# A change to a kernel

A Trainium2 kernel in raw Bass. Each change is traced through the code before it is run; then its result is given, and at the end why.

## The inputs

The reference program's inputs, by name, type and shape:

~~~text
L0_attn_x: float32 [16, 256, 128]
L0_attn_W1: float32 [128, 128]
L0_attn_b1: float32 [128]
L0_attn_W2: float32 [128, 128]
L0_attn_b2: float32 [128]
L0_attn_Wg: float32 [3072, 128]
L0_attn_bg: float32 [3072]
L0_attn_Wo: float32 [128, 1024]
L0_attn_bo: float32 [128]
L0_ffn_keys: float32 [16, 128]
L0_ffn_w1: float32 [16, 512, 128]
L0_ffn_b1: float32 [16, 512]
L0_ffn_w2: float32 [16, 128, 512]
L0_ffn_b2: float32 [16, 128]
L0_ffn_rw: float32 [16, 128]
L0_ffn_rb: float32 [16]
L1_attn_Wq: float32 [128, 128]
L1_attn_Wk: float32 [128, 128]
L1_attn_Wv: float32 [128, 128]
L1_attn_Wo: float32 [128, 128]
L1_attn_bo: float32 [128]
L1_attn_Aq: float32 [16, 128]
L1_attn_Bq: float32 [128, 16]
L1_attn_Ak: float32 [16, 128]
L1_attn_Bk: float32 [128, 16]
L1_attn_Av: float32 [16, 128]
L1_attn_Bv: float32 [128, 16]
L1_attn_Ao: float32 [16, 128]
L1_attn_Bo: float32 [128, 16]
L1_ffn_wf: float32 [128, 128]
L1_ffn_uf: float32 [128, 128]
L1_ffn_bf: float32 [128]
L1_ffn_wi: float32 [128, 128]
L1_ffn_ui: float32 [128, 128]
L1_ffn_bi: float32 [128]
L1_ffn_wc: float32 [128, 128]
L1_ffn_uc: float32 [128, 128]
L1_ffn_bc: float32 [128]
L1_ffn_wo: float32 [128, 128]
L1_ffn_uo: float32 [128, 128]
L1_ffn_bo: float32 [128]
L1_ffn_in_c: float32 [128]
~~~

## The kernel

This version passes the check below. Parts that the changes do not touch are left out, as marked.

~~~python
import concourse.bass as bass
from concourse import mybir
from contextlib import ExitStack
DT = mybir.dt
fp32, bf16, i32, u32 = DT.float32, DT.bfloat16, DT.int32, DT.uint32
ACT = mybir.ActivationFunctionType
ALU = mybir.AluOpType
B, N, D = 16, 256, 128
TOK = B * N
TT = N // 128
H, DH = 16, 64
PAIRS = H // 2
# ... lines 13 to 16 left out
H1, DH1 = 16, 8
SCALE1 = DH1 ** -0.5
RANK, LORA = 16, 1.0 / 16
NPART = 3
MROW = 64
NMAX = NPART * H // 2
# ... lines 23 to 40 left out
class Tally:
    FULL = 3
    def __init__(self, offsets):
        self.offsets = offsets
    def before(self, b, k=0):
        if not isinstance(b, int):
            n = len(self.offsets)
            return n * b + (self.before(self.FULL) - n * self.FULL + k)
        takes_place = [(c, n, any(0 <= c + o < B for o in offs)) for c in range(-3, b + 1) for n, offs in enumerate(self.offsets)]
        return sum(t for c, n, t in takes_place if (c, n) < (b, k))
# ... lines 51 to 74 left out
def build(nc, t, out):
    ctx = ExitStack()
    with ctx:
        def sb(name, shape, dt=fp32, c=ctx):
            return c.enter_context(nc.sbuf_tensor(name, shape, dt))
        def sem(name):
            return ctx.enter_context(nc.semaphore(name))
        psum = ctx.enter_context(nc.psum_tensor("psum", [128, 8 * 512], fp32))
        bank = [psum[:, i * 512:(i + 1) * 512] for i in range(8)]
        ident = sb("ident", [128, 128])
        x_all = sb("x_all", [128, B * TT, D])
# ... lines 86 to 166 left out
        cwqk = sb("cwqk", [128, 2, D])
# ... lines 168 to 171 left out
        gcol = sb("gcol", [128, 4])
# ... lines 173 to 176 left out
        qst = [sb("qst0", [128, H, N], bf16), sb("qst1", [128, H, N], bf16),
               spare[:, 2 * B * N:2 * B * N + H * N // 2].bitcast(bf16).rearrange("q (h n) -> q h n", h=H)]
        kst = [sb("kst0", [128, H, N], bf16), sb("kst1", [128, H, N], bf16),
               spare[:, 2 * B * N + H * N // 2:2 * B * N + H * N].bitcast(bf16).rearrange("q (h n) -> q h n", h=H)]
        shift = qst[0][:, :, :].rearrange("q h n -> q (h n)").bitcast(fp32).rearrange("q (n e) -> q n e", e=E)
        v32 = sb("v32", [128, 3, TT, H, 32])
        xo_all = spare[:, 0:B * N].rearrange("q (t d) -> q t d", d=D)
        pc = spare[:, B * N:2 * B * N].rearrange("q (s h j n) -> q s h j n", s=4, h=2, j=TT)
        c2 = sb("c2", [128, N])
# ... lines 186 to 197 left out
        acc, res2 = sums[:, 0:TT, :], sums[:, TT:2 * TT, :]
        x2c = sb("x2c", [128, TT, D])
        x2T = sb("x2T", [128, 3, N])
        parts = sb("parts", [128, NPART, 2 * N], bf16)
# ... lines 202 to 207 stand in the diff
        otok = sb("otok", [128, TT, D])
        oT = sb("oT", [128, N])
        x3c = sb("x3c", [128, TT, D])
        x3T = sb("x3T", [128, N])
        tf = sb("tf", [128, N])
        ti = sb("ti", [128, N])
        tg = sb("tg", [128, N])
# ... lines 215 to 223 left out
        TI, DN = [bank[4], bank[7]], [bank[5], bank[6]]
        S0, S1, PTA, PTB, OTB, J, Y, M = bank
# ... lines 226 to 228 left out
        plan_d = nc.dram_tensor("plan_d", (128, 4), i32, kind="Internal").ap()
        names = """w_in xT_in0 xT_in1 xT_in2 xT_in3 wg_in rest_in x_in wall_in cst cst2 went_on hA_mm hA_act hB_mm h_ready
            qk_mm q_ev k_ev v_mm v_ev hv_ready
            scores shifted_ready exps rinv_ready pn_ready pt_mm ptA_ev ptB_ev pv_mm ot_ev wo_mm yT_ev
# ... lines 233 to 239 stand in the diff
        def pair(b, p, off=0):
            return 8 * b + (p + off)
        def is_pair(b, p, off):
            return 0 <= 8 * b + p + off < 8 * B if isinstance(b, int) else True
        def is_batch(b, off):
            return 0 <= b + off < B if isinstance(b, int) else True
        def need(eng, name, n):
            if not isinstance(n, int) or n > 0:
                eng.wait_ge(s[name], n)
        def need_alone(eng, name, n):
            if not isinstance(n, int) or n > 0:
                eng.wait_ge(s[name], n)
                eng.sem_inc(s["went_on"], 1)
        GROUPS = B // 4
        def group(c):
            return [x[:, 8 * c:8 * c + 8, :].rearrange("q (k i) d -> q k i d", i=TT) for x in (xo_all, x_all)]
        def per_batch(v):
            return v[:, :, :].rearrange("q (o i) d -> q o i d", o=1).to_broadcast([128, 4, TT, D])
        def has(b, off):
# ... lines 259 to 277 stand in the diff
            return 0 <= 4 * i + p + off < NT if isinstance(i, int) else True
        def pad(eng, e):
            at = eng.value_load(pad_at[0:1, e:e + 1], min_val=0, max_val=DUMMY) if e < E else DUMMY
            eng.dma_start(xs[bass.ds(at, GT), :], zrow[:, :]).then_inc(s["pad_in"], 16)
# ... lines 282 to 284 left out
        def _(sp):
            def load(dst, src, signal):
                dst = dst[:, :, :] if len(dst.shape) == 3 else dst[:, :]
                sp.dma_start(dst, t[src]).then_inc(s[signal], 16)
            for dst, src in ((w1, "w1T"), (w2, "w2T"), (cols, "colsA")):
                load(dst, src, "w_in")
            for c in range(4):
                sp.dma_start(hT[:, c * (TOK // 4):(c + 1) * (TOK // 4)], t["xT"][:, c * (TOK // 4):(c + 1) * (TOK // 4)]).then_inc(s[f"xT_in{c}"], 16)
            load(wg, "wgT", "wg_in")
            for dst, src in ((ident, "ident"), (bv, "bvB"), (keysT, "keysT"), (rwT, "rwT"), (rconst, "rbB"), (wo, "woT")):
                load(dst, src, "rest_in")
            sp.dma_start(x_all[:, :, :], t["x"].rearrange("(n p) d -> p n d", p=128)).then_inc(s["x_in"], 16)
            load(wall[:, :, 0:WA + FC * D + 1], "wall", "wall_in")
            sp.wait_ge(s["plan_ready"], 1)
            sp.dma_start(plan_d, plan2[:, :, :].rearrange("q k c -> q (k c)")).then_inc(s["plan_out"], 16)
            sp.wait_ge(s["zrow_ready"], 1)
            for e in range(3):
                pad(sp, e)
            sp.wait_ge(s["plan_out"], 16)
            sp.dma_start(plan[:, :], plan_d.rearrange("(o t) c -> o (t c)", o=1)).then_inc(s["plan_in"], 16)
            for e in range(3, E // 2):
                pad(sp, e)
            sp.wait_ge(s["plan_in"], 16)
            sp.wait_ge(s["pad_in"], 16 * (E + 1))
            sp.wait_ge(s["a_done"], 4)
            def row_of(n):
                at = 2 * n + 1
                src = plan[0:1, at:at + 1] if isinstance(n, int) else plan[0:1, bass.ds(at, 1)]
                return sp.value_load(src, min_val=0, max_val=DUMMY)
            def load_rows(n, buf):
                need_alone(sp, "tin_mm", n - 3)
                sp.dma_start(xg[:, buf, :], xs[bass.ds(row_of(n), GT), :]).then_inc(s[f"xg_in{buf}"], 16)
            def store_rows(n, buf):
                need_alone(sp, "yrow_ready", n + 2)
                need_alone(sp, "ys_out", 8 * n)
                sp.dma_start(ys[bass.ds(n * GT, 2 * GT), :].rearrange("(a p) d -> p a d", a=2), yrow[:, buf:buf + 2, :]).then_inc(s["ys_out"], 16)
            for n in range(4):
                load_rows(n, n)
            def body(i):
# ... lines 324 to 329 left out
                if isinstance(i, int) and i == 0:
                    for dst, src in ((cw, "cw"), (lora_a, "lora_a"), (lora_b, "lora_b"), (gw, "gw"), (gu, "gu"), (gcol, "gcol"),
                                     (bo1, "bo1"), (bo2, "bo2")):
                        load(dst, src, "cw_in")
# ... lines 334 to 339 stand in the diff
                    need_alone(sp, "stk", 16 * NSTK * (b + 2))
                    for w in range(2):
                        sp.dma_start(qkd[w].rearrange("a r n -> r a n"), parts[:, :, w * N:(w + 1) * N]).then_inc(s["qkd_out"], 16)
                    need_alone(sp, "qkd_out", 32 * (b + 3))
                    need_alone(sp, "st_full", 8 * b)
                    rows = qkd.rearrange("w a (d h) n -> w (a d) h n", h=H1)
                    n = 0
                    for qa in range(NPART):
                        count = NPART - qa
                        sp.dma_start(kst[load][DH1 * n:DH1 * (n + count), :, :], rows[1, 0:DH1 * count, :, :]).then_inc(s["stk"], 16)
# ... lines 350 to 355 stand in the diff
                sp.wait_ge(s["fin_ready"], c + 1)
                sp.dma_start(out[c * 4 * N:(c + 1) * 4 * N, :].rearrange("(n p) d -> p n d", p=128), x_all[:, 8 * c:8 * c + 8, :]).then_inc(s["out_done"], 16)
            sp.wait_ge(s["out_done"], 16 * B // 4)
        @block.gpsimd
        def _(pool):
# ... lines 361 to 384 left out
            def body(b):
                for p in range(8):
                    if p == 3 and is_batch(b, 1):
                        need(pool, "v_mm", 4 * b + 4)
                        g.tensor_copy(hV[:, :], hT[:, bass.ds((b + 1) * N, N)]).then_inc(s["hv_ready"], 1)
                    if p == 4 and is_batch(b, -1):
                        need_alone(pool, "var_ready", b)
                        g.tensor_tensor(rstd[:, :], veps[:, :], minus_half[:, 0:TT], ALU.pow).then_inc(s["pow_ready"], 1)
                    if p == 5 and is_batch(b, -1):
                        need(pool, "x1c_ready", b)
                        g.tensor_copy(x_all[:, bass.ds((b - 1) * TT, TT), :], x1c[:, :, :]).then_inc(s["x1_kept"], 1)
                    if p < 4 and is_batch(b, -2):
                        if p == 0:
                            need_alone(pool, "pos_ready", b - 1)
# ... lines 399 to 402 left out
                    if is_pair(b, p, 0):
                        par = p % 2
                        for h in range(2):
                            need_alone(pool, "rinv_ready", 2 * pair(b, p) + (h + 1))
                            for it in range(TT):
                                n = 2 * h + it
                                x = P[:, par, it, h, 0:(N - WINDOW if it == 0 else N)]
                                g.tensor_scalar(x, x, rinv[:, par, n:n + 1], None, ALU.mult).then_inc(s["pn_ready"], 1)
            batch_loop(pool, 2, B - 1, 3, body)
            pool.wait_ge(s["scat"], 16 * B * TT * TOPK)
# ... lines 413 to 452 left out
            g.memset(v32[:, :, :, :, DH1:DH1 + 1], 1.0).then_inc(s["cleared"], 1)
# ... lines 454 to 456 left out
            g.drain().then_inc(s["cleared"], 1)
            pool.wait_ge(s["ys_out"], 8 * NT)
            def fetch(b):
                if has(b, 4):
                    g.tensor_copy(posc[:, :], pos_all[:, bass.ds((b + 4) * TT * TOPK, TT * TOPK)]).then_inc(s["posc_ready"], 1)
                    need_alone(pool, "posc_ready", b + 5)
                    need_alone(pool, "comb_done", b + 4)
                    for n in range(TT * TOPK):
                        g.indirect_dma_start(out=yk[:, n, :], out_offset=None, in_=ys,
                                             in_offset=bass.IndirectOffsetOnAxis(posc[:, n:n + 1], 0)).then_inc(s["yk_in"], 16)
            def keep(b):
                if has(b, 3) or has(b, -1):
                    n = TT * (has(b, 3) + has(b, -1))
                    need_alone(pool, "var2_ready", b + 4)
                    g.tensor_tensor(rstd2[:, 0, 0:n], ve2[:, 0, 0:n], minus_half[:, 0:n], ALU.pow).then_inc(s["pow2_ready"], 1)
                if has(b, -1):
                    need(pool, "x3_ready", b)
                    g.tensor_copy(x_all[:, bass.ds((b - 1) * TT, TT), :], x3c[:, :, :]).then_inc(s["x3_kept"], 1)
                if has(b, 3):
                    need_alone(pool, "x2_ready", b + 4)
                    g.tensor_tensor(x_all[:, bass.ds((b + 3) * TT, TT), :], x2c[:, :, :],
                                    bo1[:, :].rearrange("q (o d) -> q o d", o=1).to_broadcast([128, TT, D]), ALU.add).then_inc(s["x2_kept"], 1)
            def weigh(b):
                if has(b, 4):
                    need(pool, "yk_in", 16 * TT * TOPK * (b + 5))
                    g.tensor_copy(gcur[:, :], gate_all[:, bass.ds(b + 4, 1), :].rearrange("q o k -> q (o k)"))
                    g.drain()
                    g.tensor_tensor(yk[:, :, :], yk[:, :, :], gcur[:, :].rearrange("q (n o) -> q n o", o=1).to_broadcast([128, TT * TOPK, D]), ALU.mult)
# ... lines 485 to 490 left out
                    g.tensor_tensor(acc, acc, x_all[:, bass.ds((b + 4) * TT, TT), :], ALU.add).then_inc(s["comb_done"], 1)
            def clear_rows(b, slot):
                if has(b, 2):
                    need_alone(pool, "st_full", 8 * b)
# ... lines 495 to 512 stand in the diff
            g.tensor_tensor(xo, xo, per_batch(state), ALU.add).then_inc(s["h_pre_last"], 1)
            for c in range(GROUPS):
                if c == 1:
                    pool.wait_ge(s["h_act"], GROUPS)
# ... lines 517 to 520 left out
        def _(pe):
            mm = nc.tensor.matmul
            pe.wait_ge(s["w_in"], 48)
            def qk(b, p, n):
# ... lines 525 to 528 left out
                tok = hT[:, bass.ds(c * N, N)] if not isinstance(c, int) else hT[:, c * N:(c + 1) * N]
                mm(J[:, 0:N], wg[:, r * 128:(r + 1) * 128], tok, start=True, stop=True)
                mm(J[:, N:2 * N], wg[:, H * DH + r * 128:H * DH + (r + 1) * 128], tok, start=True, stop=True).then_inc(s["qk_mm"], 1)
            def vproj(nv, half, jt):
                need(pe, "v_ev", nv)
                c0 = 2 * H * DH + half * 512
                mm(M[:, :], hV[:, jt * 128:(jt + 1) * 128], wg[:, c0:c0 + 512], start=True, stop=True).then_inc(s["v_mm"], 1)
            for c in range(NCH + 1):
                if c < NCH:
# ... lines 538 to 541 left out
                    mm(bank[c % 2][:, :], w1[:, :], hT[:, c * 512:(c + 1) * 512], start=True, stop=True).then_inc(s["hA_mm"], 1)
                if c >= 1:
# ... lines 544 to 546 left out
                    mm(bank[2 + c % 2][:, :], w2[:, :], h1[:, (c - 1) % 2, :], start=True, stop=True).then_inc(s["hB_mm"], 1)
# ... lines 548 to 554 left out
            mm(M[:, 0:E], ones[:, :], ksq[:, :], start=True, stop=True).then_inc(s["ksq_ready"], 1)
# ... lines 556 to 560 left out
            def body(b):
                for p in range(8):
# ... lines 563 to 591 left out
                    if is_pair(b, p, -3):
# ... lines 593 to 596 left out
                        mm(Y[:, 0:N], wo[:, r, :], OT[:, par1, :], start=(r == 0), stop=(r == 7)).then_inc(s["wo_mm"], 1)
# ... lines 598 to 620 left out
            def after_attention(b, p):
# ... lines 622 to 634 left out
                if p == 7:
# ... lines 636 to 642 left out
                    mm(M[:, 2 * E:3 * E], onesb[:, :], mask[:, 1, :], start=False, stop=True).then_inc(s["m_r"], 1)
            batch_loop(pe, 2, B - 1, 2, body)
            pe.wait_ge(s["wall_in"], 16)
            for e in range(E):
                b2 = wall[:, e, WA + FC * D:WA + FC * D + 1].to_broadcast([128, D])
                mm(psum[:, e * D:(e + 1) * D], b2, ident[:, :], start=True, stop=True).then_inc(s["b2_mm"], 1)
            pe.drain().then_inc(s["a_done"], 1)
            pe.wait_ge(s["a_done"], 4)
            def rows_in(n, buf, loads):
                need(pe, f"xg_in{buf}", loads)
                need(pe, "xgT_ready", n - 1)
                nc.tensor.transpose(TI[buf % 2][:, 0:GT], xg[:, buf, :], ident[:, :]).then_inc(s["tin_mm"], 1)
            rows_in(0, 0, 16)
            rows_in(1, 1, 16)
            def tiles(i):
                if isinstance(i, int) and i == 1:
                    pe.wait_ge(s["cw_in"], 128)
                    pe.wait_ge(s["xgT_ready"], 6)
                    for k in range(4):
                        last = mm(MIS[1][:, k * D:(k + 1) * D], lora_a[:, k, :], lora_b[:, k, :], start=True, stop=True)
                    last.then_inc(s["lora_mm"], 1)
                for p in range(4):
                    n, two = 4 * i + p, p % 2
                    if is_tile(i, p, 0):
# ... lines 667 to 669 left out
                        for f in range(FC):
                            at = (f // 2) * 512 + (f % 2) * GT
                            mm(UP[two][:, at:at + GT], wA[:, p, f * 128:(f + 1) * 128], xgT[:, p, :], start=True, stop=True).then_inc(s["up_mm"], 1)
                    if isinstance(i, int) and i == 1 and p == 1:
                        pe.wait_ge(s["c_set"], 1)
                    if is_tile(i, p, 2):
                        rows_in(n + 2, (p + 2) % 4, 16 * (i + (p + 2) // 4) + 16)
                    if is_tile(i, p, -2):
# ... lines 678 to 681 left out
                        for f in range(FC):
                            last = mm(DN[two][:, 0:D], hid[:, m, f, :], wB[:, m, f * D:(f + 1) * D], start=(f == 0), stop=(f == FC - 1))
                        last.then_inc(s["dn_mm"], 1)
            batch_loop(pe, 2, NT // 4 - 1, 2, tiles)
            pe.wait_ge(s["c_set"], 1)
            pe.wait_ge(s["cleared"], 2)
            def attention(b, par):
                nxt = (par + 1) % 3
# ... lines 690 to 699 stand in the diff
                                last = mm(ST[:, (2 * k + jt) * N:(2 * k + jt + 1) * N], kst[par][:, 2 * p + k, jt * 128:(jt + 1) * 128],
                                          qst[par][:, 2 * p + k, :], start=True, stop=True)
                        last.then_inc(s["st_full"], 1)
                    off, j = quad(b, p)
# ... lines 704 to 709 stand in the diff
                                hd = 4 * j + r
                                last = mm(OB[32 * r:32 * r + 32, 0:N], v32[:, vpar, jt, hd, :], pc[:, hd // 2 % 4, r % 2, jt, :],
                                          start=(jt == 0), stop=(jt == TT - 1))
# ... lines 713 to 753 stand in the diff
                            need(pe, "x2_ready", b + 4)
                            for it in range(TT):
                                last = nc.tensor.transpose(shared(TX)[:, it * 128:(it + 1) * 128], x2c[:, it, :], ident[:, :])
                        if has(b, -1):
# ... lines 758 to 764 stand in the diff
                    return
                if p == 0:
                    need(pe, "rows_clear", b + 2)
                    need(pe, "stk", 16 * NSTK * (b + 2))
                for h in (2 * p, 2 * p + 1):
                    need(pe, "max_done", H1 * (b + 1) + (h - 2))
                    for it in range(TT):
                        last = mm(SB[(nxt + h) % 3][:, it * N:(it + 1) * N], qst[nxt][:, h, it * 128:(it + 1) * 128],
                                  kst[nxt][:, h, :], start=True, stop=True)
                    last.then_inc(s["s_full"], 1)
            def maxima_T(b, use, half, n):
                need_free(pe, b, use)
                need_alone(pe, "nm_ready", n)
                for it in range(TT):
                    last = nc.tensor.transpose(shared(use).bitcast(bf16)[0:NPART * H1 // 2, it * 128:(it + 1) * 128],
                                               nmx[:, it, half, :, :].rearrange("q a h -> q (a h)"), identb[:, :])
                last.then_inc(s[f"full{use[0]}"], 1)
            def gates(b, use):
                need_free(pe, b, use)
                for n, k in enumerate((0, 1) if use == GA else (2,)):
                    mm(shared(use)[:, n * N:(n + 1) * N], gw[:, k, :], x3T[:, :], start=True, stop=False)
                    last = mm(shared(use)[:, n * N:(n + 1) * N], gu[:, k, :], c2[:, :], start=False, stop=True)
                if use == GB:
                    for it in range(TT):
                        last = mm(shared(use)[:, N + it * D:N + (it + 1) * D], x3T[:, it * 128:(it + 1) * 128], gw[:, 3, :], start=True, stop=True)
                last.then_inc(s[f"full{use[0]}"], 1)
            attention_loop(pe, attention)
            pe.wait_ge(s["scan_done"], B + 1)
            for it in range(TT):
                last = mm(SB[0][:, it * D:(it + 1) * D], c2[:, it * 128:(it + 1) * 128], gu[:, 3, :], start=True, stop=True)
            last.then_inc(s["state_mm"], 1)
        @block.scalar
        def _(act):
            sc = nc.scalar
            act.wait_ge(s["w_in"], 48)
            def qk_evac(b, p, n):
                r = (p + 7) % 8
                need(act, "qk_mm", n + 1)
                sc.activation(qT[:, r, :], J[:, 0:N], ACT.Identity, bias=cols[:, 3 + r:4 + r]).then_inc(s["q_ev"], 1)
                sc.activation(kT[:, r, :], J[:, N:2 * N], ACT.Identity, bias=cols[:, 3 + PAIRS + r:4 + PAIRS + r]).then_inc(s["k_ev"], 1)
            for c in range(NCH + 1):
                if c < NCH:
# ... lines 807 to 809 left out
                    sc.activation(h1[:, c % 2, :], bank[c % 2][:, :], ACT.Silu, bias=cols[:, 0:1]).then_inc(s["hA_act"], 1)
                if c >= 1:
                    act.wait_ge(s["hB_mm"], c)
                    sc.activation(hT[:, (c - 1) * 512:c * 512], bank[2 + c % 2][:, :], ACT.Identity, bias=cols[:, 1:2]).then_inc(s["h_ready"], 1)
# ... lines 814 to 817 left out
            def body(b):
                for p in range(8):
# ... lines 820 to 825 left out
                    if is_pair(b, p, -2):
                        need(act, "pt_mm", 2 * pair(b, p, -1))
                        need(act, "pv_mm", pair(b, p, -3))
                        sc.activation(PT[:, par, 1, WINDOW:2 * N], PTB[:, WINDOW:2 * N], ACT.Copy).then_inc(s["ptB_ev"], 1)
                    if p == 5 and is_batch(b, -1):
                        need(act, "m_x", b)
                        sc.activation(x1T[:, :], M[:, 0:N], ACT.Copy).then_inc(s["x1T_ready"], 1)
                    if is_pair(b, p, 0):
                        need(act, "pt_mm", 2 * pair(b, p) - 2 if not isinstance(b, int) or 8 * b + p > 1 else 0)
                        for h in range(2):
                            for it in range(TT):
# ... lines 837 to 839 left out
                                last = sc.activation(P[:, par, it, h, 0:w], shifted[:, par, it, h, 0:w], ACT.Exp, scale=-1.0,
                                                     bias=least[:, par, n:n + 1], accum_out=rowsum[:, par, n:n + 1])
# ... lines 842 to 844 left out
                    if p == 5 and is_batch(b, -1):
                        for it in range(TT):
                            sc.activation(sqj[:, :], x1c[:, it, :], ACT.Square, accum_out=xsq[:, it:it + 1]).then_inc(s["xsq_ready"], 1)
                            need(act, "xsq_ready", 2 * b - 1 + it)
                    if is_pair(b, p, -2):
                        need(act, "pv_mm", pair(b, p, -1))
                        need(act, "wo_mm", pair(b, p, -3))
                        sc.activation(OT[:, par, :], OTB[:, 0:N], ACT.Copy).then_inc(s["ot_ev"], 1)
                    if p == 2 and is_batch(b, -1):
                        need(act, "wo_mm", 8 * b)
                        need(act, "m_y", b - 1)
                        sc.activation(yT[:, :], Y[:, 0:N], ACT.Identity, bias=cols[:, 2:3]).then_inc(s["yT_ev"], 1)
            batch_loop(act, 2, B - 1, 2, body)
            for k in range(0, E, 4):
                act.wait_ge(s["b2_mm"], k + 4)
                sc.copy(wall[:, k:k + 4, WA + FC * D:WCOLS], psum[:, k * D:(k + 4) * D].rearrange("q (e d) -> q e d", e=4))
# ... lines 861 to 866 left out
            def tiles(i):
                for p in range(4):
                    n, two = 4 * i + p, p % 2
                    if is_tile(i, p, 0):
                        need(act, "dn_mm", n - 3)
                        for f in range(FC):
                            at = (f // 2) * 512 + (f % 2) * GT
                            need(act, "up_mm", 4 * n + (2 * (f // 2) + 2))
                            sc.activation(hid[:, p, f, :], UP[two][:, at:at + GT], ACT.Gelu, bias=wA[:, p, F + f:F + f + 1]).then_inc(s["hid_ready"], 1)
            batch_loop(act, 2, NT // 4 - 1, 2, tiles)
            def attention(b, par):
                for p in range(8):
                    off, j = quad(b, p)
                    if has(b, 0):
                        need(act, "st_full", 8 * b + p + 1)
                        need(act, "pv_full", 4 * b + (p // 2 - 1))
# ... lines 883 to 903 stand in the diff
                        sc.activation(parts[:, 0, :], shared(QK)[:, :], ACT.Copy).then_inc(s["a1_ready"], 1)
# ... lines 905 to 930 stand in the diff
                    act.wait_ge(s["h_pre"], c + 1)
                else:
                    act.wait_ge(s["h_pre_last"], 1)
                sc.activation(xo_all[:, 8 * c:8 * c + 8, :], xo_all[:, 8 * c:8 * c + 8, :], ACT.Tanh).then_inc(s["h_act"], 1)
            for c in range(GROUPS):
                act.wait_ge(s["scale_ready"], c + 1)
                for k in range(8):
                    x = x_all[:, 8 * c + k, :]
                    last = sc.activation(x, x, ACT.Identity, scale=rstd2[:, c, k:k + 1], bias=shift2[:, c, k:k + 1])
                last.then_inc(s["fin_ready"], 1)
        @block.vector
        def _(dve):
            v = nc.vector
            dve.wait_ge(s["rest_in"], 96)
            v.tensor_tensor(ksq[:, :], keysT[:, :], keysT[:, :], ALU.mult)
            v.scalar_tensor_tensor(rmat[:, :], keysT[:, :], 2.0, rwT[:, :], ALU.mult, ALU.add)
            v.drain()
            dve.wait_ge(s["cst"], 9)
            v.tensor_scalar(first_row[:, :], first_row[:, :], 16.0, None, ALU.mult).then_inc(s["rmat_ready"], 1)
            dve.wait_ge(s["ksq_ready"], 1)
            v.tensor_tensor(rconst[:, :], rconst[:, :], M[:, 0:E], ALU.subtract).then_inc(s["rmat_ready"], 1)
# ... lines 952 to 955 left out
            def values(n, half, jt):
                need(dve, "v_mm", n)
                cs = slice(512 * half, 512 * half + 512)
                v.tensor_tensor(V[:, jt, cs], M[:, :], bv[:, cs], ALU.add).then_inc(s["v_ev"], 1)
            def body(b):
                for p in range(8):
# ... lines 962 to 966 left out
                    if is_pair(b, p, 0):
                        for h, bk in ((0, S0), (1, S1)):
                            need_alone(dve, "scores", 2 * pair(b, p) + (h + 1))
                            for it in range(TT):
# ... lines 971 to 973 left out
                                v.tensor_tensor_reduce(out=shifted[:, par, it, h, 0:w], in0=bk[:, c0:c0 + w],
                                                       in1=band[:, it, 0:w], scale=-SCALE0, scalar=3.0e38, op0=ALU.add, op1=ALU.min,
# ... lines 976 to 988 left out
                    if p == 6 and is_batch(b, -1):
# ... lines 990 to 992 left out
                        v.tensor_scalar(ntop[:, :], top[:, :, 0], -1.0, None, ALU.mult).then_inc(s["top_ready"], 1)
# ... lines 994 to 1091 left out
            v.tensor_tensor(delta[:, 1:E], past[:, 1:E], past[:, 0:E - 1], ALU.subtract).then_inc(s["plan_ready"], 1)
# ... lines 1093 to 1098 left out
            def weights_A(e, par):
                v.tensor_copy(wA[:, par, :], wall[:, bass.ds(e, 1), 0:WA].rearrange("q o c -> q (o c)")).then_inc(s["wA_ready"], 1)
            def weights_B(e, par):
                v.tensor_copy(wB[:, par, :], wall[:, bass.ds(e, 1), WA:WCOLS].rearrange("q o c -> q (o c)")).then_inc(s["wB_ready"], 1)
# ... lines 1103 to 1110 left out
            def add_lora():
                dve.wait_ge(s["cw_in"], 128)
                dve.wait_ge(s["lora_mm"], 1)
                for k in range(2):
                    v.scalar_tensor_tensor(cwqk[:, k, :].rearrange("q (d h) -> q h d", h=H1), MIS[1][:, k * D:(k + 1) * D].rearrange("q (h d) -> q h d", h=H1), LORA,
                                           cw[:, k, :].rearrange("q (h d) -> q h d", h=H1), ALU.mult, ALU.add)
                v.scalar_tensor_tensor(cw[:, 2:4, :], MIS[1][:, 2 * D:4 * D].rearrange("q (k d) -> q k d", k=2), LORA, cw[:, 2:4, :], ALU.mult, ALU.add)
                v.drain().then_inc(s["c_set"], 1)
            def prepare():
                v.tensor_copy(identb[:, :], ident[:, :])
                v.tensor_scalar(gu[:, :, :], gu[:, :, :], 0.5, None, ALU.mult)
                v.tensor_scalar(gcol[:, 0:2], gcol[:, 0:2], 0.5, None, ALU.mult)
                v.memset(c2[:, :], 0.0)
                v.drain()
                v.tensor_scalar(c2[:, :], c2[:, :], gcol[:, 3:4], 2.0, ALU.add, ALU.mult).then_inc(s["scan_done"], 1)
                npos = B * TT * TOPK
                v.tensor_tensor(shift[:, :, :], posf_all[:, :].rearrange("q (n o) -> q n o", o=1).to_broadcast([128, npos, E]),
                                first_row[:, :].rearrange("q (o e) -> q o e", o=1).to_broadcast([128, npos, E]), ALU.is_ge).then_inc(s["plan_ready"], 1)
            def tiles(i):
# ... lines 1130 to 1142 left out
                        need(dve, "ys_out", 16 * ((n - 4) // 2) if isinstance(n, int) else 32 * i + (16 * ((p - 4) // 2)))
                        v.tensor_tensor(yrow[:, m, :], DN[p % 2][:, 0:D], wB[:, m, FC * D:FC * D + D], ALU.add).then_inc(s["yrow_ready"], 1)
                    if is_tile(i, p, 2):
                        need(dve, "yrow_ready", n - 1)
                        weights_B(e, q)
# ... lines 1148 to 1159 stand in the diff
                for h in (2 * p, 2 * p + 1):
                    need(dve, "s_full", H1 * (b + 1) + (h + 1))
                    v.tensor_reduce(out=mx[:, :, h], in_=SB[(par + 1 + h) % 3].rearrange("q (i n) -> q i n", i=TT),
                                    axis=mybir.AxisListType.X, op=ALU.max).then_inc(s["max_done"], 1)
            def minus_maxima(half):
                m = mx[:, :, half * H1 // 2:(half + 1) * H1 // 2]
                n = [nmx[:, :, half, k, :] for k in range(NPART)]
                v.drain()
                v.tensor_scalar(n[0], m, -1.0, None, ALU.mult)
                v.drain()
                v.scalar_tensor_tensor(mrest[:, :, :], m, -1.0, n[0], ALU.mult, ALU.subtract)
# ... lines 1171 to 1173 left out
                v.tensor_tensor(n[2], mrest[:, :, :], n[1], ALU.subtract).then_inc(s["nm_ready"], 1)
            def norm_tiles(b):
                first = 0 if has(b, 3) else TT
                outs = [x2c[:, it, :] for it in range(TT)] if has(b, 3) else []
                return sums[:, first:, :], outs + ([x3c[:, it, :] for it in range(TT)] if has(b, -1) else [])
            def norms_start(b):
                if has(b, 3):
                    need(dve, "comb_done", b + 4)
# ... lines 1182 to 1188 stand in the diff
                moments(v, x, n, st2, mv2[:, 0], nh2[:, 0, 0:n], ve2[:, 0, 0:n]).then_inc(s["var2_ready"], 1)
            def norms_end(b):
                x, outs = norm_tiles(b)
                n = len(outs)
                need(dve, "pow2_ready", b + 4)
                refine(v, rstd2[:, 0, 0:n], nh2[:, 0, 0:n], u2[:, 0:n])
                if has(b, 3):
                    need(dve, "x2_kept", b + 3)
# ... lines 1197 to 1203 stand in the diff
                if has(b, -1):
                    done[-1].then_inc(s["x3_ready"], 1)
            def attention(b, par):
                for p in range(8):
                    if p == 0 and has(b, 0):
                        minus_maxima(1)
                    if p == 4 and has(b, 1):
# ... lines 1211 to 1242 stand in the diff
                xo, xt = group(c)
                v.tensor_tensor(xo, xo, per_batch(state), ALU.add).then_inc(s["h_pre"], 1)
            def squared(c):
                x, h = x_all[:, 8 * c:8 * c + 8, :], xo_all[:, 8 * c:8 * c + 8, :]
                if c < GROUPS - 1:
# ... lines 1248 to 1253 left out
            def scales(c):
                dve.wait_ge(s["pow3_ready"], c + 1)
                refine(v, rstd2[:, c, :], nh2[:, c, :], u2[:, :])
                v.scalar_tensor_tensor(shift2[:, c, :], mv2[:, c, :, 0], -1.0, rstd2[:, c, :], ALU.mult, ALU.mult).then_inc(s["scale_ready"], 1)
            dve.wait_ge(s["x3_kept"], B + 1)
# ... lines 1259 to 1263 left out
def laid_out(inputs):
# ... lines 1265 to 1283 left out
    r["ident"] = np.eye(128, dtype=np.float32)
# ... lines 1285 to 1309 left out
~~~

## The check

Each version is built for the chip and then run in the instruction-level simulator with its race detector on. The run must end, and the outputs must be finite and agree with the reference within bounds. A version can fail by a data race, a semaphore race, a deadlock, NaN or inf, wrong values, a read of memory that it has not written, or a refusal by the build. The simulator fills memory that was never written with NaN and refuses most reads of bytes that still belong to an earlier tile. The race detector takes semaphore waits and drains, with what follows from them, as order. Queue order serves between TensorE's matmuls and transposes, except in the row-tile case below; on another engine it does not order a compute instruction's write after an earlier compute instruction's read, whatever the distance. It also counts as data races, when nothing orders them, two engines on one PSUM bank and 32-partition quadrant, reads included; two matmuls from different row tiles of one tiling mode into one bank and quadrant; and two Pool instructions in which different Q7 cores both read or both write the same 16 partitions, the cores being counted from each operand's start partition. A wait on an engine's compute instruction covers its earlier compute instructions. Most reads of SBUF or PSUM bytes last written under another tensor's name are refused, padding included.

## Change 1, to the kernel above

~~~diff
--- before.py
+++ after.py
@@ -202,6 +202,7 @@
         rest = sb("rest", [128, 2 * N])
         mx = sb("mx", [128, TT, H])
         mrest = sb("mrest", [128, TT, H // 2])
+        mrow = sb("mrow", [NMAX, 2, N], bf16)
         nmx = sb("nmx", [128, TT, 2, NPART, H // 2], bf16)
         oTc = sb("oTc", [128, N])
         dinv = sb("dinv", [128, TT, 4])
@@ -233,7 +234,7 @@
             m_y var_ready pow_ready x1c_ready m_x x1T_ready m_l mask_ready m_r pos_ready xsq_ready x1_kept scat exp_w top_ready
             ksq_ready rmat_ready a_done plan_ready zrow_ready plan_out plan_in pad_in
             b2_mm xg_in0 xg_in1 xg_in2 xg_in3 tin_mm xgT_ready wA_ready wB_ready up_mm hid_ready dn_mm yrow_ready ys_out
-            cw_in lora_mm c_set cleared st_full exps1 s_full max_done pv_full o_free full0 full1 free0 free1 a1_ready parts_ready
+            cw_in lora_mm c_set cleared mrow_in to_full to_free st_full exps1 s_full max_done pv_full o_free full0 full1 free0 free1 a1_ready parts_ready
             qkd_out stk rows_clear nm_ready x2_ready x2_kept x3_ready x3_kept gate_act scan_done
             yk_in comb_done var2_ready pow2_ready posc_ready state_mm state_ready h_pre h_pre_last last_sum var3_ready pow3_ready scale_ready h_act fin_ready out_done""".split()
         s = {n: sem(n) for n in names}
@@ -259,19 +260,20 @@
             return 0 <= b + off < B if isinstance(b, int) else True
         PRODUCTS = [(0, 0), (0, 1), (0, 2), (1, 0), (1, 1), (2, 0)]
         NSTK = len(PRODUCTS) + NPART
-        TO3, TMB, QK, TOT, VP, TO0, WO = (1, 0), (0, 0), (0, 1), (1, 1), (0, 2), (1, 2), (0, 3)
-        GB, TMA, TO1, TX, GA, TO2 = (1, 3), (1, 4), (0, 5), (1, 5), (0, 4), (0, 6)
-        tally = [Tally([(0,), (2,), (1,), (-1,), (-2,), (0,), (0,)]), Tally([(-1,), (-1,), (0,), (-2,), (1,), (3, -1)])]
-        TOS = [TO3, TO0, TO1, TO2]
+        TMB, TOT, WO, GB, TX = (0, 0), (0, 1), (0, 2), (0, 3), (0, 4)
+        QK, VP, GA, TMA = (1, 0), (1, 1), (1, 2), (1, 3)
+        tally = [Tally([(0,), (-1,), (-1,), (-2,), (3, -1)]), Tally([(2,), (1,), (-2,), (1,)])]
         ST = psum[:, 0:1024]
         SB = [bank[2], bank[3], bank[4]]
-        OB, MIS = bank[5], [bank[6], bank[7]]
+        OB, TO, MIS = bank[5][:, 0:N], bank[5][:, N:2 * N], [bank[6], bank[7]]
         def shared(use):
             return MIS[use[0]]
         def need_full(eng, b, use):
             need(eng, f"full{use[0]}", tally[use[0]].before(b, use[1] + 1))
         def need_free(eng, b, use, done=0):
             need(eng, f"free{use[0]}", tally[use[0]].before(b, use[1] + done))
+        def need_x2T_x3T(eng, b):
+            need(eng, f"free{TX[0]}", tally[TX[0]].before(b))
         def quad(b, p):
             return (-1, 3) if p < 2 else (0, p // 2 - 1)
         def is_tile(i, p, off):
@@ -334,6 +336,8 @@
             batch_loop(sp, 2, NT // 4 - 1, 2, body)
             sp.wait_ge(s["ys_out"], 8 * NT)
             def attention(b, par):
+                if has(b, 0):
+                    spread_maxima(b, TMB, par, 1)
                 if has(b, 2):
                     load = (par + 2) % 3
                     need_alone(sp, "parts_ready", b + 3)
@@ -350,6 +354,13 @@
                         for k in range(count):
                             sp.dma_start(qst[load][DH1 * (n + k):DH1 * (n + k + 1), :, :], rows[0, DH1 * qa:DH1 * (qa + 1), :, :]).then_inc(s["stk"], 16)
                         n += count
+                if has(b, 1):
+                    spread_maxima(b, TMA, (par + 1) % 3, 0)
+            def spread_maxima(b, use, slot, half):
+                need_alone(sp, f"free{use[0]}", tally[use[0]].before(b, use[1] + 1))
+                hh = H1 // 2
+                sp.dma_start(qst[slot][MROW:MROW + NMAX, half * hh:half * hh + hh, :],
+                             mrow[:, half, :].rearrange("q (o n) -> q o n", o=1).to_broadcast([NMAX, hh, N])).then_inc(s["mrow_in"], 16)
             sp.wait_ge(s["cleared"], 2)
             attention_loop(sp, attention)
             for c in range(B // 4):
@@ -495,18 +506,29 @@
                     g.drain()
                     g.memset(qst[slot][MROW:MROW + NMAX, :, :].rearrange("q h n -> q (h n)").bitcast(fp32), 0.0).then_inc(s["rows_clear"], 1)
                     g.drain()
+            def new_state(b):
+                if has(b, -2):
+                    need_alone(pool, "gate_act", b - 1)
+                    g.tensor_scalar(tf[:, :], tf[:, :], 1.0, 0.5, ALU.add, ALU.mult)
+                    g.tensor_scalar(ti[:, :], ti[:, :], 1.0, None, ALU.add)
+                    g.drain()
+                    g.tensor_tensor(c2[:, :], c2[:, :], tf[:, :], ALU.mult)
+                    g.tensor_tensor(tg[:, :], tg[:, :], ti[:, :], ALU.mult)
+                    g.drain()
+                    g.tensor_tensor(c2[:, :], c2[:, :], tg[:, :], ALU.add).then_inc(s["scan_done"], 1)
             def outputs(b, par):
                 fetch(b)
                 keep(b)
                 clear_rows(b, (par + 2) % 3)
                 weigh(b)
+                new_state(b)
             pool.sem_inc(s["x3_kept"], 1)
             for b in range(-4, 3):
                 outputs(b, b % 3)
             with pool.Fori(0, 3) as i:
                 for k in range(3):
                     outputs(3 * i + (3 + k), k)
-            for b in range(B - 4, B + 1):
+            for b in range(B - 4, B + 2):
                 outputs(b, b % 3)
             xo, xt = group(GROUPS - 1)
             pool.wait_ge(s["state_ready"], 1)
@@ -690,10 +712,7 @@
                 for p in range(8):
                     if has(b, 0):
                         if p % 4 == 0:
-                            if p == 0:
-                                need_free(pe, b - 1, TMA, 1)
-                            else:
-                                need_free(pe, b, TMB, 1)
+                            need(pe, "mrow_in", 16 * (2 * b + (1 + p // 4)))
                         need(pe, "exps1", 8 * b + p)
                         for k in range(2):
                             for jt in range(TT):
@@ -704,6 +723,7 @@
                     if p % 2 == 0 and has(b, off):
                         need(pe, "exps1", 8 * b + p)
                         need(pe, "o_free", 4 * b + (p // 2 - 1))
+                        need(pe, "to_free", 4 * b + (p // 2 - 1))
                         vpar = par if off == 0 else (par + 2) % 3
                         for jt in range(TT):
                             for r in range(4):
@@ -713,41 +733,40 @@
                         last.then_inc(s["pv_full"], 1)
                     if p == 4 and has(b, -2):
                         need(pe, "scan_done", b - 1)
-                        need_free(pe, b, TO3)
+                        need_x2T_x3T(pe, b)
                         gates(b, GA)
                         gates(b, GB)
                     if p == 5 and has(b, 1):
                         maxima_T(b, TMA, 0, 2 * b + 3)
                     if p % 2 == 1 and has(b, off):
-                        use = TOS[(p - 1) // 2]
-                        need_free(pe, b, use)
                         need(pe, "o_free", 4 * b + (p - 1) // 2)
                         for it in range(TT):
-                            last = nc.tensor.transpose(shared(use)[:, it * 128:(it + 1) * 128], oTc[:, it * 128:(it + 1) * 128], ident[:, :])
-                        last.then_inc(s[f"full{use[0]}"], 1)
+                            last = nc.tensor.transpose(TO[:, it * 128:(it + 1) * 128], oTc[:, it * 128:(it + 1) * 128], ident[:, :])
+                        last.then_inc(s["to_full"], 1)
                     if p == 1 and has(b, 0):
                         maxima_T(b, TMB, 1, 2 * b + 2)
                     if p == 1 and has(b, 2):
                         need_free(pe, b, QK)
-                        need_free(pe, b, TO3)
+                        need_x2T_x3T(pe, b)
                         mm(shared(QK)[:, 0:N], cwqk[:, 0, :], x2T[:, (par + 2) % 3, :], start=True, stop=True)
-                        mm(shared(QK)[:, N:2 * N], cwqk[:, 1, :], x2T[:, (par + 2) % 3, :], start=True, stop=True).then_inc(s["full0"], 1)
+                        mm(shared(QK)[:, N:2 * N], cwqk[:, 1, :], x2T[:, (par + 2) % 3, :], start=True, stop=True).then_inc(s[f"full{QK[0]}"], 1)
                     if p == 2 and has(b, -1):
                         need_free(pe, b, TOT)
+                        need(pe, "to_free", 4 * b)
                         for it in range(TT):
                             last = nc.tensor.transpose(shared(TOT)[:, it * 128:(it + 1) * 128], otok[:, it, :], ident[:, :])
-                        last.then_inc(s["full1"], 1)
+                        last.then_inc(s[f"full{TOT[0]}"], 1)
                     if p == 2 and has(b, 1):
                         need_free(pe, b, VP)
                         for jt in range(TT):
                             last = mm(shared(VP)[:, jt * D:(jt + 1) * D], x2T[:, nxt, jt * 128:(jt + 1) * 128], cw[:, 2, :], start=True, stop=True)
-                        last.then_inc(s["full0"], 1)
+                        last.then_inc(s[f"full{VP[0]}"], 1)
                     if p == 3 and has(b, -1):
                         need_free(pe, b, WO)
                         need_free(pe, b, TOT, 1)
                         for it in range(TT):
                             last = mm(shared(WO)[:, it * D:(it + 1) * D], oT[:, it * 128:(it + 1) * 128], cw[:, 3, :], start=True, stop=True)
-                        last.then_inc(s["full0"], 1)
+                        last.then_inc(s[f"full{WO[0]}"], 1)
                     if p == 5 and (has(b, 3) or has(b, -1)):
                         need_free(pe, b, TX)
                         if has(b, 3):
@@ -758,7 +777,7 @@
                             need(pe, "x3_ready", b)
                             for it in range(TT):
                                 last = nc.tensor.transpose(shared(TX)[:, N + it * 128:N + (it + 1) * 128], x3c[:, it, :], ident[:, :])
-                        last.then_inc(s["full1"], 1)
+                        last.then_inc(s[f"full{TX[0]}"], 1)
                     scores(b, p, nxt)
             def scores(b, p, nxt):
                 if not has(b, 1):
@@ -883,21 +902,18 @@
                         sc.activation(pc[:, p % 4, :, :, :].rearrange("q h j n -> q (h j n)"), ST, ACT.Exp, scale=SCALE1).then_inc(s["exps1"], 1)
                     if p % 2 == 0 and has(b, off):
                         need(act, "pv_full", 4 * b + p // 2)
-                        if p > 0 and (p > 2 or has(b, -1)):
-                            need_full(act, b, TOS[p // 2 - 1])
-                        if p == 0:
-                            need(act, "full0", tally[0].before(b))
-                        sc.activation(oTc[:, :], OB[:, 0:N], ACT.Copy).then_inc(s["o_free"], 1)
+                        need(act, "to_full", 4 * b + (p // 2 - 1))
+                        sc.activation(oTc[:, :], OB, ACT.Copy).then_inc(s["o_free"], 1)
                     if p == 2 and has(b, -1):
                         need_full(act, b, TOT)
-                        sc.activation(oT[:, :], shared(TOT)[:, 0:N], ACT.Copy).then_inc(s["free1"], 1)
+                        sc.activation(oT[:, :], shared(TOT)[:, 0:N], ACT.Copy).then_inc(s[f"free{TOT[0]}"], 1)
                     if p == 2 and has(b, 1):
                         need_full(act, b, VP)
                         for jt in range(TT):
                             last = sc.activation(v32[:, (par + 1) % 3, jt, :, 0:DH1], shared(VP)[:, jt * D:(jt + 1) * D].rearrange("q (h d) -> q h d", h=H1), ACT.Copy)
-                        last.then_inc(s["free0"], 1)
+                        last.then_inc(s[f"free{VP[0]}"], 1)
                     if p == 1 and has(b, 0):
-                        maxima_row(b, TMB, par, 1)
+                        maxima_row(b, TMB, 1)
                     if p == 1 and has(b, 2):
                         need_full(act, b, QK)
                         need(act, "qkd_out", 32 * (b + 2))
@@ -905,26 +921,23 @@
                     if p == 4 and has(b, -2):
                         need_full(act, b, GA)
                         sc.activation(tf[:, :], shared(GA)[:, 0:N], ACT.Tanh, bias=gcol[:, 0:1], scale=0.5)
-                        sc.activation(ti[:, :], shared(GA)[:, N:2 * N], ACT.Tanh, bias=gcol[:, 1:2], scale=0.5).then_inc(s["free0"], 1)
+                        sc.activation(ti[:, :], shared(GA)[:, N:2 * N], ACT.Tanh, bias=gcol[:, 1:2], scale=0.5).then_inc(s[f"free{GA[0]}"], 1)
                     if p == 4 and has(b, -2):
                         need_full(act, b, GB)
                         sc.activation(tg[:, :], shared(GB)[:, 0:N], ACT.Tanh, bias=gcol[:, 2:3]).then_inc(s["gate_act"], 1)
-                        sc.activation(xo_all[:, bass.ds((b - 2) * TT, TT), :].rearrange("q i d -> q (i d)"), shared(GB)[:, N:2 * N], ACT.Copy).then_inc(s["free1"], 1)
+                        sc.activation(xo_all[:, bass.ds((b - 2) * TT, TT), :].rearrange("q i d -> q (i d)"), shared(GB)[:, N:2 * N], ACT.Copy).then_inc(s[f"free{GB[0]}"], 1)
                     if p == 5 and has(b, 1):
-                        maxima_row(b, TMA, (par + 1) % 3, 0)
+                        maxima_row(b, TMA, 0)
                     if p == 5 and (has(b, 3) or has(b, -1)):
                         need_full(act, b, TX)
                         if has(b, 3):
                             last = sc.activation(x2T[:, par, :], shared(TX)[:, 0:N], ACT.Copy)
                         if has(b, -1):
                             last = sc.activation(x3T[:, :], shared(TX)[:, N:2 * N], ACT.Copy)
-                        last.then_inc(s["free1"], 1)
-            def maxima_row(b, use, slot, half):
+                        last.then_inc(s[f"free{TX[0]}"], 1)
+            def maxima_row(b, use, half):
                 need_full(act, b, use)
-                hh = H1 // 2
-                sc.activation(qst[slot][MROW:MROW + NMAX, half * hh:half * hh + hh, :],
-                              shared(use).bitcast(bf16)[0:NMAX, 0:N].rearrange("q (o n) -> q o n", o=1).to_broadcast([NMAX, hh, N]),
-                              ACT.Copy).then_inc(s[f"free{use[0]}"], 1)
+                sc.activation(mrow[:, half, :], shared(use).bitcast(bf16)[0:NMAX, 0:N], ACT.Copy).then_inc(s[f"free{use[0]}"], 1)
             attention_loop(act, attention)
             for c in range(GROUPS):
                 if c < GROUPS - 1:
@@ -1148,12 +1161,6 @@
                 if isinstance(i, int) and i == 1:
                     prepare()
             batch_loop(dve, 2, NT // 4 - 1, 2, tiles)
-            def new_state(b):
-                need(dve, "gate_act", b - 1)
-                v.scalar_tensor_tensor(c2[:, :], tf[:, :], 1.0, c2[:, :], ALU.add, ALU.mult)
-                v.scalar_tensor_tensor(tg[:, :], ti[:, :], 1.0, tg[:, :], ALU.add, ALU.mult)
-                v.drain()
-                v.scalar_tensor_tensor(c2[:, :], c2[:, :], 0.5, tg[:, :], ALU.mult, ALU.add).then_inc(s["scan_done"], 1)
             def row_maxima(b, p, par):
                 if not has(b, 1):
                     return
@@ -1182,7 +1189,7 @@
                 if has(b, -1):
                     need_full(dve, b, WO)
                     need(dve, "x2_kept", b)
-                    v.tensor_tensor(res2, shared(WO)[:, 0:N].rearrange("q (i d) -> q i d", i=TT), x_all[:, bass.ds((b - 1) * TT, TT), :], ALU.add).then_inc(s["free0"], 1)
+                    v.tensor_tensor(res2, shared(WO)[:, 0:N].rearrange("q (i d) -> q i d", i=TT), x_all[:, bass.ds((b - 1) * TT, TT), :], ALU.add).then_inc(s[f"free{WO[0]}"], 1)
                     v.drain()
                 x, outs = norm_tiles(b)
                 n = len(outs)
@@ -1197,7 +1204,7 @@
                 if has(b, -1):
                     need(dve, "x3_kept", b)
                 else:
-                    need(dve, "full1", tally[1].before(b))
+                    need(dve, f"full{TX[0]}", tally[TX[0]].before(b))
                 done = [v.tensor_scalar(outs[k], x[:, k, :], mv2[:, 0, k, 0:1], rstd2[:, 0, k:k + 1], ALU.subtract, ALU.mult) for k in range(n)]
                 if has(b, 3):
                     done[TT - 1].then_inc(s["x2_ready"], 1)
@@ -1211,32 +1218,29 @@
                         minus_maxima(0)
                     off, j = quad(b, p)
                     if p % 2 == 1 and has(b, off):
-                        use = TOS[(p - 1) // 2]
-                        need_full(dve, b, use)
-                        o = shared(use)[:, 0:N].rearrange("q (i r c) -> q i r c", i=TT, r=4)
+                        need(dve, "to_full", 4 * b + (p - 1) // 2)
+                        o = TO.rearrange("q (i r c) -> q i r c", i=TT, r=4)
                         v.reciprocal(dinv[:, :, :], o[:, :, :, DH1])
                         v.drain()
                         for it in range(TT):
                             last = v.tensor_tensor(otok[:, it, 32 * j:32 * j + 32].rearrange("q (r c) -> q r c", r=4), o[:, it, :, 0:DH1],
                                                    dinv[:, it, :].rearrange("q (r o) -> q r o", o=1).to_broadcast([128, 4, DH1]), ALU.mult)
-                        v.drain().then_inc(s[f"free{use[0]}"], 1)
+                        v.drain().then_inc(s["to_free"], 1)
                     if p == 3 and (has(b, 3) or has(b, -1)):
                         norms_start(b)
                     if p == 4 and (has(b, 3) or has(b, -1)):
                         norms_end(b)
-                    if p == 6 and has(b, -2):
-                        new_state(b)
                     row_maxima(b, p, par)
                     if p == 1 and has(b, 2):
                         need(dve, "a1_ready", b + 3)
-                        v.tensor_tensor(rest[:, :], shared(QK)[:, :], parts[:, 0, :], ALU.subtract).then_inc(s["free0"], 1)
+                        v.tensor_tensor(rest[:, :], shared(QK)[:, :], parts[:, 0, :], ALU.subtract).then_inc(s[f"free{QK[0]}"], 1)
                         v.drain()
                         v.tensor_copy(parts[:, 1, :], rest[:, :])
                         v.drain()
                         v.tensor_tensor(parts[:, 2, :], rest[:, :], parts[:, 1, :], ALU.subtract).then_inc(s["parts_ready"], 1)
             attention_loop(dve, attention)
             dve.wait_ge(s["state_mm"], 1)
-            need(dve, "free1", tally[1].before(B + 2))
+            need(dve, f"free{GB[0]}", tally[GB[0]].before(B + 2))
             v.tensor_tensor(state[:, :, :], SB[0][:, 0:N].rearrange("q (i d) -> q i d", i=TT), bo2[:, :].rearrange("q (o d) -> q o d", o=1).to_broadcast([128, TT, D]), ALU.add)
             v.drain().then_inc(s["state_ready"], 1)
             for c in range(GROUPS - 1):
~~~

### Trace

1. Hunks in order.
- `mrow = sb("mrow", [NMAX, 2, N], bf16)`: 24 partitions, 1024 B each.
- Names gain `mrow_in`, `to_full`, `to_free`.
- Bank 6 (`MIS[0]`) now holds TMB, TOT, WO, GB, TX; bank 7 holds QK, VP, GA, TMA, with new tallies. `OB` is bank 5 columns 0:256 and `TO` columns 256:512. `need_x2T_x3T` is new.
- SP gains `spread_maxima`, a broadcast DMA from `mrow` to `qst` rows 64..87.
- Pool gains `new_state`, with the loop extended to b=17.
- PE: ST waits on `mrow_in`, pv on `to_free`; transposes go to `TO`; TOT waits `to_free`.
- ACT: `oTc` waits `to_full`; maxima go to `mrow`; free semaphores are renamed.
- DVE loses `new_state`, reads `TO`, increments `to_free`; the `norms_end` and final waits are renamed.

2. Do the tallies match the order of use? PE per batch on bank 6: TMB p=1, TOT p=2, WO p=3, GB p=4, TX p=5. On bank 7: QK p=1, VP p=2, GA p=4, TMA p=5. Offsets `[(0,), (-1,), (-1,), (-2,), (3, -1)]` and `[(2,), (1,), (-2,), (1,)]` equal the `has` guards. For a symbolic b every offset occurs, so 5 and 4 uses per batch hold. Each use waits for the earlier ones' frees, so one is open at a time. Free signals: ACT for TMB, TOT, GB, TX, VP, GA, TMA; DVE for WO and QK, one each. Mixed ACT and DVE increments on one semaphore cannot cross, because the next use starts only after the last free.

3. Does bank 5 collide, now that OB and TO share it? The Trainium skill's PSUM page says any two engines on one bank and quadrant collide, even at disjoint columns. At b=1, p=0: pv waits `o_free` 3 and `to_free` 3, raising `pv_full` to 4. ACT waits `pv_full` 4 and `to_full` 3, reads OB, `o_free` 4. PE p=1 waits `o_free` 4, writes TO, `to_full` 4. DVE waits `4 * b + (p - 1) // 2` = 4, reads TO, and its drain gives `to_free` 4. pv at p=2 waits `to_free` 4. At b=0, p=2 both pv waits are 0, and `pv_full` becomes 1. At b=16, p=0 the waits are 63. Strict rotation PE, ACT, PE, DVE: no overlap.

4. Do the start flags harm accumulation? A TO transpose clears bits over the bank, but pv's pairs `start=(jt == 0)` finish in queue order before it and OB has already been read. Bits alone are cleared, not TO data. pv slices `OB[32 * r:32 * r + 32, 0:N]` stay within OB's 256 columns.

5. `otok` and `oTc`. TOT at p=2 waits `to_free` 4b, which is DVE's p=1 drain after writing `otok`. DVE's next `otok` write, p=3, waits `to_full` 4b+1, issued on PE after TOT; the wait covers the earlier TOT reads. `oTc` is rewritten after `to_full` of the preceding quad.

6. `x2T`, `x3T`, `x2c`, `x3c`. `need_x2T_x3T` asks `free0` for all uses up to b-1, including TX(b-1); at b=-2 that is 1, TX of b=-3. QK(b) reads batch b+2, written at b-1: covered. Gates read `x3T` of batch b-2, written at b-1: covered. Who orders DVE's `x2c` write against TX(b-1)? With `has(b, -1)`, `need_full(dve, b, WO)` on the same bank is later than TX(b-1); otherwise `full{TX[0]}` at `before(b)`.

7. `mrow` and `mrow_in`. First trip: TMA at b=-1 gives 16. PE at b=0, p=0 waits `16 * (2 * b + (1 + p // 4))` = 16; TMB at b=0 gives 32 and p=4 waits 32. Middle b=5: 176, then 192. Last b=15, p=4: 512, the total. Could two of these DMAs mix their increments? TMB(b+1) is issued after `free0`, which follows PE's transposes at p=1, which follow the p=0 wait for TMA(b). TMA(b) likewise follows the p=4 wait. One is in flight at a time. ACT's rewrite of a half comes after a PE full that follows PE's wait for that half's DMA.

8. Spread target. Pool's memset of rows 64..87 is ordered through `need(pe, "rows_clear", b + 2)` at scores p=0, before TMA. Half 0 heads 0..7 are read by scores at p=0..3, earlier in PE's queue than TMA; half 1 heads finish at p=7, before TMB at b+1. The next memset waits `st_full` 8b, past the slot's last ST. The DMA is bf16 to bf16, `[24, 8, 256]` on both sides; the repeated side is the source, which the DMA page allows. Semaphore `free` rides on the ACT copy that writes `mrow`, so the bytes are written before the read.

9. Pool `new_state`. b=2 waits `gate_act` 1, on the `tg` activation; that covers `tf` and `ti` before it on ACT. Are PE's reads of `c2` over? ACT's `tg` needed GB full, which follows all gate matmuls on `c2`. DVE's first `c2` is ordered through PE's `scan_done` 1. After Pool's step at b, `scan_done` = b; PE at b+1 waits b, and only then can ACT rewrite `tf`. b=17 makes 17, which PE's final `B + 1` wants. The arithmetic, c2·0.5(tf+1) + tg(ti+1), equals the removed form. Drains separate each dependent pair, the operands are fp32 in SBUF starting at partition 0, and other operations in `outputs(17)` printed here are off by `has`.

10. Deadlock? Pool at b stops in `new_state(b)` until ACT's p=4. By then `keep(b)`, `clear_rows(b)` and `weigh(b)` are issued, and PE up to p=4 needs `scan_done` b-1, `rows_clear` b+2, DVE's `norms_start` (`comb_done` b+4 from `weigh(b-1)`, `x2_kept` b from `keep(b-4)`). `norms_end(b)` wants `pow2_ready` from `keep(b)`, reached after `new_state(b-1)`. No cycle. SP: TMB(b) waits ACT p=1; `parts_ready` b+3 comes from DVE p=1, whose ACT side wants `qkd_out` of b-1; TMA(b) waits ACT p=5. PE's p=4 wait needs only the first, and its next p=0 wait the last. PE p=2 wants DVE p=1's `to_free` and `free1` of QK: DVE's heads 2, 3 are scored at PE p=1. Closed.

11. The tail. `need(dve, "free0", before(18))` counts every bank 6 use, so the last `xo_all` write by GB at b=17 is done before the state is added. First use of bank 6 is TX at b=-3, after `x2_ready` 1, which DVE gives after its tile loop. The SBUF total cannot be formed from the printed lines; growth is 1 KiB per partition.

12. Weighing. No failure was found in any place traced. The riskiest access is bank 5 shared by OB and TO, closed by `need(pe, "to_free", 4 * b + (p // 2 - 1))`; second is the spread DMA, closed by the `mrow_in` wait. What remains open is the hidden space total and omitted lines. Forecast: the version should pass.

Verdict before the run: it passes the check (chance of passing: 83 in 100).

### Result

The version passed the check. It also gave the right result on a Trainium2 chip.

## Why change 1 passed

A near version failed with a data race:

~~~text
PsumBankConflict: PSUM bank conflict (core 0): PE WRITE(psum) and the earlier Activation READ(psum) both use PSUM bank 6, partitions 0-31, and nothing orders them: the earlier instruction is Activation instruction #1754 and engine PE is only synchronized with Activation instructions through #1753.
Prior Instruction I-7256 : ACT Activation wait:S[full0]>=6 out=[dt.bfloat16@mrow_set+256:[[512, 24], [1, 256]]] in=[dt.bfloat16@psum_set+6144:[[8192, 24], [1, 256]], 0, 1, 0] func=ActivationFunctionType.Copy  update:S[mrow_ready]++1
[cut]
~~~

From that version to this one:

~~~diff
--- before.py
+++ after.py
@@ -235,5 +235,5 @@
             ksq_ready rmat_ready a_done plan_ready zrow_ready plan_out plan_in pad_in
             b2_mm xg_in0 xg_in1 xg_in2 xg_in3 tin_mm xgT_ready wA_ready wB_ready up_mm hid_ready dn_mm yrow_ready ys_out
-            cw_in lora_mm c_set cleared mrow_ready mrow_in to_full to_free st_full exps1 s_full max_done pv_full o_free full0 full1 free0 free1 a1_ready parts_ready
+            cw_in lora_mm c_set cleared mrow_in to_full to_free st_full exps1 s_full max_done pv_full o_free full0 full1 free0 free1 a1_ready parts_ready
             qkd_out stk rows_clear nm_ready x2_ready x2_kept x3_ready x3_kept gate_act scan_done
             yk_in comb_done var2_ready pow2_ready posc_ready state_mm state_ready h_pre h_pre_last last_sum var3_ready pow3_ready scale_ready h_act fin_ready out_done""".split()
@@ -338,5 +338,5 @@
             def attention(b, par):
                 if has(b, 0):
-                    spread_maxima(par, 1, 2 * b + 2)
+                    spread_maxima(b, TMB, par, 1)
                 if has(b, 2):
                     load = (par + 2) % 3
@@ -356,7 +356,7 @@
                         n += count
                 if has(b, 1):
-                    spread_maxima((par + 1) % 3, 0, 2 * b + 3)
-            def spread_maxima(slot, half, n):
-                need_alone(sp, "mrow_ready", n)
+                    spread_maxima(b, TMA, (par + 1) % 3, 0)
+            def spread_maxima(b, use, slot, half):
+                need_alone(sp, f"free{use[0]}", tally[use[0]].before(b, use[1] + 1))
                 hh = H1 // 2
                 sp.dma_start(qst[slot][MROW:MROW + NMAX, half * hh:half * hh + hh, :],
@@ -938,6 +938,5 @@
             def maxima_row(b, use, half):
                 need_full(act, b, use)
-                sc.activation(mrow[:, half, :], shared(use).bitcast(bf16)[0:NMAX, 0:N], ACT.Copy).then_inc(s["mrow_ready"], 1)
-                sc.sem_inc(s[f"free{use[0]}"], 1)
+                sc.activation(mrow[:, half, :], shared(use).bitcast(bf16)[0:NMAX, 0:N], ACT.Copy).then_inc(s[f"free{use[0]}"], 1)
             attention_loop(act, attention)
             for c in range(GROUPS):
~~~

The place most easily broken is the hand-back of a shared bank after the maxima are copied out. From b=1 on, PE's next use of bank 6 is held behind that copy only by `free0`, through `need_free`, so that increment must mean that ACT's read of PSUM has finished. Here it rides on the copy itself: `sc.activation(mrow[:, half, :], ..., ACT.Copy).then_inc(s[f"free{use[0]}"], 1)`.

The near version put `mrow_ready` on the copy and raised the free semaphore by a separate `sc.sem_inc(s[f"free{use[0]}"], 1)`. The message shows the result: the ACT copy carries `update:S[mrow_ready]++1`, and PE is synchronized with Activation only through #1753 while the copy is #1754. The message cuts off PE's instruction; the copy waits `full0`>=6, so the writer is likely the next bank 6 use.

The deciding rule is on the Trainium skill's PSUM page: a sequencer instruction's increment can fire while the earlier engine instruction is in flight, so the increment belongs on the engine instruction that does the work. The message agrees.

With one increment left on the copy, SP's `spread_maxima` must wait on the same semaphore, at `tally[use[0]].before(b, use[1] + 1)`, a count that includes the maxima's own free.

The trace in hindsight. The forecast was right. Step 8 decided it with "rides on the ACT copy that writes `mrow`", though it used this for SP's read of `mrow`; for PE's reuse of the bank, step 2 counted one free signal per use without asking which instruction carries it. Step 6's answer, that with `has(b, -1)` the wait `need_full(dve, b, WO)` comes later than TX(b-1), holds: for b=1 to 12 it covers `x2c` and `x3c`, and from b=13 there is no `x2c` write, so it guards only `x3c`. Step 10's deadlock chain and step 11's untotalled space rested partly on left-out lines; the pass settles that the build and simulator accept them.

To carry over. When a PSUM bank is handed back by semaphore, check that the increment is attached to the engine instruction that reads the bank, or to a later compute instruction or a drain of that engine, not to a separate `sem_inc` after it with no wait or drain between; and if one increment then serves two waiters, check both counts.
